# A change to a kernel

A Trainium2 kernel in Tile. Each change is traced through the code before it is run; then its result is given, and at the end why.

## The inputs

From the reference program:

~~~python
kernel_name = 'mk_adj_preln_d2_adj_512_3f3451'
def setup_inputs(seed: int = 0):
    np.random.seed(seed)
    _w = jnp.asarray
    def _rec_inputs():
        import jax
        import jax.numpy as jnp
        _gk = jax.random.key(seed)
        x = -0.0002928 + 1 * jax.random.normal(jax.random.fold_in(_gk, 1), (32, 512, 512), jnp.float32)
        _a = jax.random.bernoulli(jax.random.fold_in(_gk, 2), 0.0078125, (512, 512))
        _af = _a.astype(jnp.float32)
        adj = _af
        return x, adj
    x, adj = _rec_inputs()
    def _L0_gnn_setup():
        import jax, jax.numpy as jnp
        import numpy as np
        B, N, D, H = (4, 2048, 512, 8)
        HD = D // H
        key = jax.random.key(seed)
        ks = jax.random.split(key, 10)
        x = jax.random.normal(ks[0], (B, N, D), dtype=jnp.float32)
        adj = (jax.random.uniform(ks[1], (N, N)) < 0.1).astype(jnp.float32)
        s = 1.0 / np.sqrt(D)
        Wq = jax.random.normal(ks[2], (D, D), dtype=jnp.float32) * s
        Wk = jax.random.normal(ks[3], (D, D), dtype=jnp.float32) * s
        Wv = jax.random.normal(ks[4], (D, D), dtype=jnp.float32) * s
        Wo = jax.random.normal(ks[5], (D, D), dtype=jnp.float32) * s
        bq = jnp.zeros((D,), jnp.float32)
        bk = jnp.zeros((D,), jnp.float32)
        bv = jnp.zeros((D,), jnp.float32)
        bo = jnp.zeros((D,), jnp.float32)
        return {'x': x, 'adj': adj, 'Wq': Wq, 'bq': bq, 'Wk': Wk, 'bk': bk, 'Wv': Wv, 'bv': bv, 'Wo': Wo, 'bo': bo}
    _L0_gnn_all = _L0_gnn_setup()
    _L0_gnn_in = {k: v for k, v in _L0_gnn_all.items() if k in ('Wq', 'bq', 'Wk', 'bk', 'Wv', 'bv', 'Wo', 'bo', )}
    del _L0_gnn_all
    def _L1_gnn_setup():
        import jax, jax.numpy as jnp
        import numpy as np
        ALPHA = 0.2
        key = jax.random.key(seed)
        k0, k1, k2, k3 = jax.random.split(key, 4)
        B, N, C, F = (64, 1024, 512, 512)
        x = jax.random.normal(k0, (B, N, C), dtype=jnp.float32)
        W = jax.random.normal(k1, (C, F), dtype=jnp.float32) * (1.414 / np.sqrt(C + F))
        a = jax.random.normal(k2, (2 * F, 1), dtype=jnp.float32) * (1.414 / np.sqrt(2 * F + 1))
        beta = jnp.ones((1,), dtype=jnp.float32)
        mask = (jax.random.uniform(k3, (N, N)) < 0.3).astype(jnp.float32)
        return {'x': x, 'W': W, 'a': a, 'beta': beta, 'mask': mask}
    _L1_gnn_all = _L1_gnn_setup()
    _L1_gnn_in = {k: v for k, v in _L1_gnn_all.items() if k in ('W', 'a', 'beta', )}
    del _L1_gnn_all
    return {
        "x": x,
        "adj": adj,
        "L0_gnn_Wq": _L0_gnn_in["Wq"],
        "L0_gnn_bq": _L0_gnn_in["bq"],
        "L0_gnn_Wk": _L0_gnn_in["Wk"],
        "L0_gnn_bk": _L0_gnn_in["bk"],
        "L0_gnn_Wv": _L0_gnn_in["Wv"],
        "L0_gnn_bv": _L0_gnn_in["bv"],
        "L0_gnn_Wo": _L0_gnn_in["Wo"],
        "L0_gnn_bo": _L0_gnn_in["bo"],
        "L1_gnn_W": _L1_gnn_in["W"],
        "L1_gnn_a": _L1_gnn_in["a"],
        "L1_gnn_beta": _L1_gnn_in["beta"],
    }
~~~

## The kernel

This version passes the check below.

~~~python
from contextlib import ExitStack
import concourse.bass as bass
import concourse.tile as tile
from concourse import mybir
from concourse.bass import ts
from concourse.masks import make_identity
from concourse._compat import with_exitstack
F32 = mybir.dt.float32
BF16 = mybir.dt.bfloat16
I32 = mybir.dt.int32
AF = mybir.ActivationFunctionType
ALU = mybir.AluOpType
AX = mybir.AxisListType
BY_HAND = {
    mybir.EngineType.PE, mybir.EngineType.DVE, mybir.EngineType.Pool, mybir.EngineType.Activation,
}
P = 128
HD = 64
NEG = -1e9
EPS = 1e-5
ALPHA = 0.2
BIG = 3.0e38
VS = 2.0 ** 60
RMAX = 2.0 ** 60
H = 256
A11, A12, NA22, S1, S2, S3, S4 = range(7)
GAP = (12.0, 14.0, 28.0, 24.0)
GAPS = {0: (14.0, 1.0, 4.0, 24.0), 1: (12.0, 12.0, 2.0, 24.0)}
def product(nc, out, lhsT, rhs, start=True, stop=True, onto=False):
    for s in range(0, out.shape[0], HD):
        nc.tensor.matmul(
            out[s : s + HD], lhsT[:, s : s + HD], rhs, start=start, stop=stop, skip_group_check=onto
        )
def bcast_rows(ap, n):
    return bass.AP(tensor=ap.tensor, offset=ap.offset, ap=[[0, P], [1, n]])
@with_exitstack
def kernel_body(
    ctx: ExitStack,
    tc: tile.TileContext,
    x: bass.AP,
    adj: bass.AP,
    Wq: bass.AP,
    bq: bass.AP,
    Wk: bass.AP,
    bk: bass.AP,
    Wv: bass.AP,
    bv: bass.AP,
    Wo: bass.AP,
    bo: bass.AP,
    W: bass.AP,
    a: bass.AP,
    beta: bass.AP,
    out: bass.AP,
):
    nc = tc.nc
    B, N, D = x.shape
    T = N // P
    C = D // P
    NP = D // P
    const = ctx.enter_context(tc.tile_pool(name="const", bufs=1))
    def ctile(shape, name, dt=F32):
        return const.tile(shape, dt, name=name, tag=name)
    wq, wk, wv, wo = (ctile([P, 7, 2, H], n) for n in ("wq", "wk", "wv", "wo"))
    w1 = ctile([P, C, D], "w1")
    mhalf = ctile([P, T], "mhalf")
    nc.gpsimd.memset(mhalf, -0.5)
    ident = ctile([P, P], "ident")
    make_identity(nc, ident)
    ones = ctile([P, P], "ones")
    nc.gpsimd.memset(ones, 1.0)
    bq_c, bk_c, bv_c = ctile([P, C], "bq_c"), ctile([P, C], "bk_c"), ctile([P, C], "bv_c")
    for dst, src in ((bq_c, bq), (bk_c, bk), (bv_c, bv)):
        nc.gpsimd.dma_start(
            dst, bass.AP(tensor=src.tensor, offset=src.offset, ap=[[1, P], [P, C]]),
            allow_slow_non_contiguous=True,
        )
    beta_b = ctile([P, 1], "beta_b")
    nc.gpsimd.dma_start(beta_b, bcast_rows(beta, 1))
    adjT = ctile([P, T, N], "adjT", BF16)
    nmT = ctile([P, T, N], "nmT", BF16)
    edge8 = ctile([P, N], "edge8")
    wa1_r, wa2_r = ctile([P, D], "wa1_r"), ctile([P, D], "wa2_r")
    c_row = ctile([P, D], "c_row")
    fin = ctile([P, T, 2], "fin")
    dmax = ctile([P, 2, T], "dmax")
    rsum = ctile([P, B, NP], "rsum")
    bad = ctile([P, T], "bad")
    flag = ctile([1, 1], "flag", I32)
    dram = ctx.enter_context(tc.tile_pool(name="dram", bufs=2, space=bass.MemoryType.DRAM))
    def as_row(dst, col, name, mix=False):
        d = dram.tile([N], F32, name=f"row_{name}", tag="row")
        if mix:
            nc.sync.dma_start(d.rearrange("(p t) -> p t", t=T), col)
        else:
            nc.sync.dma_start(d.rearrange("(t p) -> p t", p=P), col, allow_slow_non_contiguous=True)
        nc.sync.dma_start(dst, d.unsqueeze(0).to_broadcast([P, N]))
    def mixed(ap):
        return ap.rearrange("p (q t) -> p t q", t=T)
    nc.vector.memset(fin, 0.0)
    nc.vector.memset(dmax, 0.0)
    fast = ExitStack()
    work = fast.enter_context(tc.tile_pool(name="work", bufs=2))
    psum = fast.enter_context(tc.tile_pool(name="psum", bufs=1, space=bass.MemoryType.PSUM))
    def wtile(shape, name, tag, bufs, dt=F32):
        return work.tile(shape, dt, name=name, tag=tag, bufs=bufs)
    clock = {"pe": 0.0, "dve": 0.0}
    spare, ends = [], []
    def run_spare(i):
        _, ready, cost, fn, _ = spare.pop(i)
        clock["dve"] = max(clock["dve"], ready) + cost
        fn()
    def pe(us):
        clock["pe"] += us
        till = clock["pe"] + 0.4
        while True:
            due = [i for i, (_, t, _) in enumerate(ends) if t <= till]
            fits = [
                (by, i) for i, (_, t, cost, _, by) in enumerate(spare)
                if max(clock["dve"], t) + cost <= till
            ]
            if due:
                ends.pop(due[0])[2]()
            elif fits:
                run_spare(min(fits)[1])
            else:
                return
    def dve(us):
        clock["dve"] = max(clock["dve"], clock["pe"]) + us
    def later(key, wait, by, cost, fn):
        now = max(clock["dve"], clock["pe"])
        spare.append((key, now + wait, cost, fn, now + by))
    def then(key, fn, wait=0.0):
        ends.append((key, clock["dve"] + wait, fn))
    def need(key):
        if any(e[0] == key for e in spare + ends):
            need_(key)
            clock["pe"] = max(clock["pe"], clock["dve"])
    def need_(key):
        while True:
            mine = [i for i, e in enumerate(ends) if e[0] == key]
            todo = [i for i, e in enumerate(spare) if e[0] == key]
            if mine:
                ends.pop(mine[0])[2]()
            elif todo:
                run_spare(todo[0])
            else:
                return
    adj_sb = []
    def load_adj():
        for t in range(T):
            r = wtile([P, N], f"adj_{t}", "at", 4)
            nc.sync.dma_start(r, adj.rearrange("(p t) k -> t p k", t=T)[t])
            adj_sb.append(r)
    def edges():
        e0 = wtile([P, T], "e0", "e0", 1)
        for t in range(T):
            nc.vector.tensor_reduce(e0[:, t : t + 1], adj_sb[t], axis=AX.X, op=ALU.max)
        nc.vector.tensor_scalar(e0, e0, 0.0, HD ** -0.5, op0=ALU.not_equal, op1=ALU.mult)
        as_row(edge8, e0, "e0", mix=True)
    def masks():
        for k, tag in enumerate(("x", "po", "pd", "s")):
            p = psum.tile([P, N], F32, name=f"pa_{k}", tag=tag)
            for t in range(T):
                nc.tensor.transpose(p[:, ts(t, P)], adj_sb[t][:, ts(k, P)], ident)
            nc.scalar.copy(
                adjT[:, k, :].rearrange("p (l t h) -> p t h l", t=T, h=T),
                p.rearrange("p (t h l) -> p t h l", t=T, h=T),
            )
        def mask(k):
            m = wtile([P, N], f"m_{k}", "y", 3)
            nc.vector.tensor_scalar(m, edge8, -(HD ** 0.5), 1.0, op0=ALU.mult, op1=ALU.add)
            m_ = m.rearrange("p (t q) -> p t q", t=T)
            nc.vector.tensor_tensor(m_, mixed(adjT[:, k, :]), m_, op=ALU.max)
            nc.vector.tensor_scalar(nmT[:, k, :], m, -NEG, NEG, op0=ALU.mult, op1=ALU.add)
        def other(t):
            sq = wtile([P, N], f"sq_{t}", "y", 3)
            nc.vector.scalar_tensor_tensor(sq, adj_sb[t], -1.0, adj_sb[t], op0=ALU.add, op1=ALU.mult)
            nc.vector.tensor_reduce(
                bad[:, t : t + 1], sq, axis=AX.X, op=ALU.max, apply_absolute_value=True
            )
        for k in range(T):
            later("nm", 1.0, 5.0, 1.9, lambda k=k: mask(k))
        for t in range(T):
            later("bad", 1.0, 200.0, 1.4, lambda t=t: other(t))
    def load_blocks(w, ap, name, queue):
        a21 = wtile([P, 2, H], f"a21_{name}", "hn", 4)
        for dst, r, c in ((w[:, A11], 0, 0), (w[:, NA22], 1, 1), (a21, 0, 1), (w[:, A12], 1, 0)):
            queue.dma_start(dst, ap[ts(r, H), ts(c, H)].rearrange("(c p) f -> p c f", p=P))
        return a21
    def combine(eng, w, a21, scale=None):
        if scale is not None:
            for t in (w[:, A11], w[:, A12], w[:, NA22], a21):
                eng.tensor_scalar(t, t, scale, 1.0, op0=ALU.mult, op1=ALU.mult)
        eng.tensor_tensor(w[:, S1], a21, w[:, NA22], op=ALU.add)
        eng.tensor_tensor(w[:, S2], w[:, S1], w[:, A11], op=ALU.subtract)
        eng.tensor_tensor(w[:, S3], w[:, A11], a21, op=ALU.subtract)
        eng.tensor_tensor(w[:, S4], w[:, A12], w[:, S2], op=ALU.subtract)
        eng.tensor_scalar(w[:, NA22], w[:, NA22], -1.0, 1.0, op0=ALU.mult, op1=ALU.mult)
    def value_row(a21, bvr):
        nc.gpsimd.dma_start(c_row, bcast_rows(bo, D))
        p = psum.tile([P, D], F32, name="pc", tag="x")
        for c in range(C):
            for o, blocks in enumerate(((wo[:, A11], wo[:, A12]), (a21, wo[:, NA22]))):
                product(
                    nc, p[:, ts(o, H)], bvr[:, c, :], blocks[c // 2][:, c % 2, :],
                    start=c == 0 and o == 0, stop=c == C - 1 and o == 1,
                )
        nc.vector.tensor_add(c_row, c_row, p)
        combine(nc.gpsimd, wo, a21)
    def row_constants():
        wa = wtile([P, 2, C], "wa", "wa", 1)
        def dot(g, c, ar):
            scr = wtile([P, D], f"scr_{g}_{c}", "y", 3)
            nc.vector.tensor_tensor_reduce(
                scr, w1[:, c, :], ar, 1.0, 0.0,
                op0=ALU.mult, op1=ALU.add, accum_out=wa[:, g, c : c + 1],
            )
            if c == C - 1:
                as_row((wa1_r, wa2_r)[g], wa[:, g, :], f"wa{g}")
        for g in range(2):
            ar = wtile([P, D], f"a_{g}", "s1", 1)
            nc.sync.dma_start(ar, bass.AP(tensor=a.tensor, offset=a.offset + g * D, ap=[[0, P], [1, D]]))
            for c in range(C):
                later("wa", 4.0, 60.0, 0.75, lambda g=g, c=c, ar=ar: dot(g, c, ar))
    def stats(src, name, mv):
        st = wtile([P, 6], f"st_{name}", "st", 4)
        nc.vector.bn_stats(st, src)
        nc.vector.bn_aggr(mv, st)
    def root(rstd, mv):
        nc.vector.tensor_scalar_add(rstd, mv[:, :, 1], EPS)
        nc.gpsimd.tensor_tensor(rstd, rstd, mhalf[:, : rstd.shape[1]], op=ALU.pow)
    def load(b):
        xs = []
        for t in range(T):
            r = wtile([P, D], f"x_{b}_{t}", "x", 4)
            (nc.scalar if b == 0 and t % 2 else nc.sync).dma_start(r, x[b, ts(t, P), :])
            xs.append(r)
        return xs
    def norm0(b, xs, wait=30.0, more=10.0):
        mv = wtile([P, T, 2], f"mv0_{b}", "mv0", 2)
        rstd = wtile([P, T], f"rs0_{b}", "rs0", 2)
        def first(t):
            stats(xs[t], f"a{b}_{t}", mv[:, t, :])
            n = T if b else 2
            if (t + 1) % n == 0:
                root(rstd[:, t + 1 - n : t + 1], mv[:, t + 1 - n : t + 1, :])
                for u in range(t + 1 - n, t + 1):
                    later(("x", b), more, more + 5.0, 0.55, lambda u=u: second(u))
        def second(t):
            nc.vector.tensor_scalar(
                xs[t], xs[t], mv[:, t, 0:1], rstd[:, t : t + 1], op0=ALU.subtract, op1=ALU.mult
            )
        for t in range(T):
            later(("x", b), wait, wait + 20.0, 0.95, lambda t=t: first(t))
    def pair(b, name, p, tag, bufs):
        return wtile([P, 2, N], f"{name}_{b}_{p}", tag, bufs)
    def block(pairs, k):
        i, j = divmod(k, 2)
        return pairs[i][:, :, ts(j, H)]
    def combos(b, name, pairs):
        b11, b12, b21, b22 = (block(pairs, k) for k in range(4))
        t2, t3 = (wtile([P, 2, H], f"{name}{i}_{b}", "T", 5) for i in (2, 3))
        nc.gpsimd.tensor_tensor(t3, b22, b12, op=ALU.subtract)
        nc.gpsimd.tensor_tensor(b12, b12, b11, op=ALU.subtract)
        nc.gpsimd.tensor_tensor(t2, b22, b12, op=ALU.subtract)
        return {"b11": b11, "b21": b21, "b22": b22, "t1": b12, "t2": t2, "t3": t3}
    def first_combo(b, name, pair0, eng):
        t1 = wtile([P, 2, H], f"{name}1_{b}", "T", 5)
        eng.tensor_tensor(t1, pair0[:, :, H:], pair0[:, :, :H], op=ALU.subtract)
        return t1
    def other_combos(b, name, pairs, t1):
        b11, b12, b21, b22 = (block(pairs, k) for k in range(4))
        t2, t3 = (wtile([P, 2, H], f"{name}{i}_{b}", "T", 5) for i in (2, 3))
        nc.gpsimd.tensor_tensor(t2, b22, t1, op=ALU.subtract)
        nc.gpsimd.tensor_tensor(t3, b22, b12, op=ALU.subtract)
        return {"b11": b11, "b21": b21, "b22": b22, "t1": t1, "t2": t2, "t3": t3}
    def fourth(b, name, B):
        B["t4"] = wtile([P, 2, H], f"{name}4_{b}", "T", 5)
        nc.gpsimd.tensor_tensor(B["t4"], B["t2"], B["b21"], op=ALU.subtract)
    def turn(b, st):
        xs = st["x"]
        need(("x", b))
        h = [pair(b, "hT", i, "hP", 2) for i in range(2)]
        def turned(p, c):
            for t in range(T):
                nc.tensor.transpose(p[:, ts(t, P)], xs[t][:, ts(c, P)], ident)
        for c, tag in ((2, "po"), (3, "qz")):
            p = psum.tile([P, 1 if c == 2 else 2, N], F32, name=f"pn{c}_{b}", tag=tag)[:, 0, :]
            turned(p, c)
            nc.scalar.activation(h[1][:, c - 2, :], p, AF.Relu)
        p = psum.tile([P, 2, N], F32, name=f"pn0_{b}", tag="s")
        for c in range(2):
            turned(p[:, c, :], c)
        nc.scalar.activation(h[0], p, AF.Relu)
        pe(2.4)
        st["h"] = h
    def seven(name, w, B, tokens, one, two, scale=1.0, more=None):
        def times(p, a, bl, start, onto=False):
            for m in range(2):
                for c in range(2):
                    wb, hb = w[:, a, c, :], B[bl][:, c, :]
                    lhsT, rhs = (hb, wb) if tokens else (wb, hb)
                    product(
                        nc, p[:, ts(m, H)], lhsT[:, ts(m, P)], rhs,
                        start=start and m == 0 and c == 0, stop=m == 1 and c == 1, onto=onto,
                    )
            pe(1.73)
        def tile1(tag):
            return psum.tile([P, N], F32, name=f"{tag}_{name}", tag=tag)
        x_ = tile1("x")
        times(x_, A11, "b11", True)
        y_ = tile1("y")
        nc.scalar.copy(y_, x_)
        yield
        qz = psum.tile([P, 2, N], F32, name=f"qz_{name}", tag="qz")
        z_ = qz[:, 1, :]
        times(qz[:, 0, :], S1, "t1", True)
        q_ = wtile([P, N], f"q5_{name}", "q5", 1)
        nc.scalar.activation(q_, qz[:, 0, :], AF.Copy, scale=scale)
        if more:
            more(q_)
        yield
        times(y_, S2, "t2", False, onto=True)
        nc.scalar.copy(z_, y_)
        yield
        times(x_, A12, "b21", False, onto=True)
        one(0, 0, x_)
        yield
        times(z_, S3, "t3", False, onto=True)
        two(1, 1, z_, q_)
        yield
        times(y_, S4, "b22", False, onto=True)
        two(0, 1, y_, q_)
        yield
        times(z_, NA22, "t4", False, onto=True)
        one(1, 0, z_)
    def halves(p):
        return p[:, 0:H], p[:, H:]
    def proj_q(b, st):
        q = st["qT"] = [wtile([P, N], f"qT_{b}_{f}", "qT", 4) for f in range(C)]
        def one(i, k, p):
            for m, ph in enumerate(halves(p)):
                f = 2 * i + m
                nc.vector.scalar_tensor_tensor(
                    q[f][:, ts(k, H)], ph, bq_c[:, f : f + 1], edge8[:, ts(k, H)],
                    op0=ALU.add, op1=ALU.mult,
                )
                dve(0.4)
        def two(i, k, p, r):
            for m, (ph, rh) in enumerate(zip(halves(p), halves(r))):
                f = 2 * i + m
                qh = q[f][:, ts(k, H)]
                nc.vector.scalar_tensor_tensor(
                    qh, ph, bq_c[:, f : f + 1], rh, op0=ALU.add, op1=ALU.add
                )
                dve(0.4)
                nc.gpsimd.tensor_tensor(qh, qh, edge8[:, ts(k, H)], op=ALU.mult)
        return seven(f"q{b}", wq, st["hT"], False, one, two)
    def proj_k(b, st):
        kT = st["kT"] = [wtile([P, N], f"kT_{b}_{f}", "kT", 4) for f in range(C)]
        def one(i, k, p):
            for m, ph in enumerate(halves(p)):
                f = 2 * i + m
                nc.scalar.activation(
                    kT[f][:, ts(k, H)], ph, AF.Identity, bias=bk_c[:, f : f + 1]
                )
        def two(i, k, p, r):
            for m, (ph, rh) in enumerate(zip(halves(p), halves(r))):
                f = 2 * i + m
                nc.vector.scalar_tensor_tensor(
                    kT[f][:, ts(k, H)], ph, bk_c[:, f : f + 1], rh, op0=ALU.add, op1=ALU.add
                )
                dve(0.4)
        return seven(f"k{b}", wk, st["hT"], False, one, two)
    def quarter(p):
        return p.rearrange("p (t f) -> p t f", t=2)
    def proj_v(b, st):
        v = st["v"] = [pair(b, "v", i, "vP", 2) for i in range(2)]
        def one(i, k, p):
            nc.scalar.copy(v[k][:, :, ts(i, H)], quarter(p))
        def two(i, k, p, r):
            nc.vector.tensor_tensor(v[k][:, :, ts(i, H)], quarter(p), quarter(r), op=ALU.add)
            dve(0.75)
        return seven(f"v{b}", wv, st["hT"], True, one, two)
    held, finished = [], set()
    def release():
        while held:
            held.pop(0)()
    def gap(b, j):
        return GAPS.get(b, GAP)[j]
    def scores(b, j, k, st, tag):
        if tag == "xy":
            ps = [psum.tile([P, N], F32, name=f"ps{s}_{b}_{j}_{k}", tag=tag[s]) for s in range(2)]
        else:
            p = psum.tile([P, 2, N], F32, name=f"ps_{b}_{j}_{k}", tag=tag)
            ps = [p[:, s, :] for s in range(2)]
        for s in range(2):
            rows = slice(s * HD, (s + 1) * HD)
            nc.tensor.matmul(
                ps[s], st["kT"][j][rows, ts(k, P)], st["qT"][j][rows, :], start=True, stop=True
            )
        pe(0.87)
        e = wtile([P, 2, N], f"e_{b}_{j}_{k}", "e", 4)
        if tag == "xy":
            for s in range(2):
                nc.vector.tensor_tensor(e[:, s, :], ps[s], nmT[:, k, :], op=ALU.add)
            dve(1.38)
        else:
            nc.vector.tensor_tensor(
                e, p, nmT[:, k, :].unsqueeze(1).to_broadcast([P, 2, N]), op=ALU.add
            )
            dve(1.2)
        st["e"][j].append(e)
        early = b == 0 and j < 2
        def total(k, e):
            if k == 1:
                st["es"][j] = wtile([P, 2, N], f"es_{b}_{j}", "es", 1)
            one, es = (st["e"][j][0] if k == 1 else st["es"][j]), st["es"][j]
            (nc.gpsimd if early else nc.vector).tensor_tensor(es, one, e, op=ALU.add)
        def rest():
            nc.scalar.activation(e, e, AF.Exp)
            if k and early:
                total(k, e)
            elif k:
                held.append(lambda: later(
                    "es", 2.2 if k < T - 1 else 1.2, gap(b, j) - 6.0 + k, 1.2, lambda: total(k, e)
                ))
                if ((b, j - 1) if j else (b - 1, NP - 1)) in finished or (b, j) == (0, 0):
                    release()
        if k < T - 1:
            rest()
        else:
            then("e", rest)
    def values(b, j, st):
        need("e")
        need("es")
        po = st["po"] = psum.tile([P, N], F32, name=f"po_{b}_{j}", tag="po")
        e, v = st["e"][j], st["v"]
        for k in range(T):
            for s in range(2):
                nc.tensor.matmul(
                    po[s * HD : (s + 1) * HD, :],
                    v[k // 2][:, k % 2, (2 * j + s) * HD : (2 * j + s + 1) * HD],
                    e[k][:, s, :], start=k == 0, stop=k == T - 1,
                )
        pe(3.5)
        if j % 2 == 0:
            st["o"].append(pair(b, "oT", j // 2, "oP", 3))
        nc.scalar.copy(st["o"][j // 2][:, j % 2, :], po)
    def finish(b, j, st):
        need("rd")
        pd = psum.tile([P, N], F32, name=f"pd_{b}_{j}", tag="pd")
        for s in range(2):
            nc.tensor.matmul(
                pd[s * HD : (s + 1) * HD, :], ones[:, :HD], st["es"][j][:, s, :], start=True, stop=True
            )
        pe(0.95)
        o = st["o"][j // 2][:, j % 2, :]
        rd = wtile([P, N], f"rd_{b}_{j}", "rd", 1)
        def divide(k):
            nc.vector.reciprocal(rd[:, ts(k, H)], pd[:, ts(k, H)])
            if k:
                then("rd", rest)
        def rest():
            junk = wtile([P, N], f"rj_{b}_{j}", "rj", 1, BF16)
            nc.scalar.activation(junk, rd, AF.Copy, accum_out=rsum[:, b, j : j + 1])
            nc.gpsimd.tensor_tensor(o, o, rd, op=ALU.mult)
        finished.add((b, j))
        release()
        for k in range(2):
            later("rd", 0.0, gap(b, (j + 1) % NP) + 3.0, 1.7, lambda k=k: divide(k))
    def residual(b, st, i, tag="x1", bufs=3):
        r = pair(b, "x1", i, tag, bufs)
        nc.sync.dma_start(r, x[b, ts(i, H), :].rearrange("(t p) f -> p t f", p=P))
        for t in range(2):
            nc.gpsimd.tensor_tensor(r[:, t, :], r[:, t, :], c_row, op=ALU.add)
        st["x1"].append(r)
    def out_proj(b, st):
        x1 = st["x1"]
        st["mv"] = wtile([P, T, 2], f"mv1_{b}", "mv1", 2)
        st["s12"] = wtile([P, 2, T], f"s12_{b}", "s12", 2)
        st["hn"] = [None] * T
        def add(i, k, p):
            r = x1[k][:, :, ts(i, H)]
            nc.vector.scalar_tensor_tensor(r, quarter(p), 1.0 / VS, r, op0=ALU.mult, op1=ALU.add)
            dve(0.75)
        def one(i, k, p):
            add(i, k, p)
            if i == 1:
                norm1(b, st, (0, 1))
        def two(i, k, p, r):
            add(i, k, p)
            if i == 0:
                norm1(b, st, (2, 3))
        def more(q_):
            for i in (1, 0):
                r = x1[1][:, :, ts(i, H)]
                nc.gpsimd.tensor_tensor(r, r, quarter(q_), op=ALU.add)
        return seven(f"w{b}", wo, st["oT"], True, one, two, 1.0 / VS, more)
    def norm1(b, st, rows):
        key = ("hn", b)
        mv = st["mv"][:, rows[0] : rows[-1] + 1, :]
        rstd = wtile([P, 2], f"rs1_{b}_{rows[0]}", "rs1", 2)
        def first(i):
            t = rows[i]
            stats(st["x1"][t // 2][:, t % 2, :], f"b{b}_{t}", mv[:, i, :])
            if i:
                root(rstd, mv)
                later(key, 2.5, 6.0, 0.4, second)
        def second():
            nb = wtile([P, 2], f"nb_{b}_{rows[0]}", "nb", 2)
            nc.vector.scalar_tensor_tensor(nb, mv[:, :, 0], -1.0, rstd, op0=ALU.mult, op1=ALU.mult)
            def rest(i):
                t = rows[i]
                hn = wtile([P, D], f"hn_{b}_{t}", "hn" if b < B - 1 else "x", 4)
                nc.scalar.activation(
                    hn, st["x1"][t // 2][:, t % 2, :], AF.Relu,
                    bias=nb[:, i : i + 1], scale=rstd[:, i : i + 1],
                )
                st["hn"][t] = hn
                for g, r in ((0, wa1_r), (1, wa2_r)):
                    later(key, 1.2, 10.0, 0.8, lambda t=t, g=g, r=r: third(t, g, r))
            for i in range(2):
                then(key, lambda i=i: rest(i), 1.8 * i)
        def third(t, g, r):
            scr = wtile([P, D], f"scr_{b}_{t}_{g}", "y", 3)
            nc.vector.tensor_tensor_reduce(
                scr, st["hn"][t], r, 1.0, 0.0, op0=ALU.mult, op1=ALU.add,
                accum_out=st["s12"][:, g, t : t + 1],
            )
            st["dots"] += 1
            if st["dots"] == 2 * T:
                logits(b, st)
        for i in range(2):
            later(key, 0.0, 6.0, 0.95, lambda i=i: first(i))
    def logits(b, st):
        s12 = st["s12"]
        row = wtile([P, N], f"s1_{b}", "s1", 1)
        as_row(row, s12[:, 0, :], f"s1_{b}", mix=True)
        def start(k):
            z = wtile([P, N], f"at_{b}_{k}", "at" if b < B - 1 else "qT", 4)
            nc.vector.scalar_tensor_tensor(
                z, row, s12[:, 1, k : k + 1], adjT[:, k, :], op0=ALU.add, op1=ALU.mult
            )
            nc.vector.scalar_tensor_tensor(z, z, ALPHA, z, op0=ALU.mult, op1=ALU.max)
            st["at"].append(z)
            def rest():
                nc.scalar.activation(z, z, AF.Exp)
                if k:
                    later(("at", b), 1.0, 8.0, 0.75, total)
            def total():
                if k == 1:
                    st["as"] = wtile([P, N], f"as_{b}", "as", 1)
                nc.vector.tensor_tensor(st["as"], st["at"][0] if k == 1 else st["as"], z, op=ALU.add)
            then(("at", b), rest)
        for k in range(T):
            later(("at", b), 4.5, 20.0, 1.5, lambda k=k: start(k))
    def diagonal(b, st):
        need(("hn", b))
        need(("at", b))
        pd = psum.tile([P, T, HD], F32, name=f"pe_{b}", tag="x")
        for t in range(T):
            product(nc, pd[:, t, :], mixed(st["as"])[:, t, :], ones[:, :HD], start=True, stop=True)
        pe(0.25)
        bd = wtile([P, T], f"bd_{b}", "bd", 2)
        nc.vector.tensor_scalar(bd, pd[:, :, 0], beta_b, 1.0, op0=ALU.mult, op1=ALU.mult)
        rd = wtile([P, T], f"rd1_{b}", "rd1", 2)
        nc.vector.reciprocal(rd, pd[:, :, 0])
        st["rd1"] = rd
        for k in range(T):
            d = mixed(st["at"][k])[:, k, :]
            nc.vector.scalar_tensor_tensor(d, ident, bd[:, k : k + 1], d, op0=ALU.mult, op1=ALU.add)
        dve(2.0)
        nc.vector.scalar_tensor_tensor(fin, st["mv"], 0.0, fin, op0=ALU.mult, op1=ALU.add)
        nc.vector.tensor_tensor(dmax[:, 0, :], dmax[:, 0, :], pd[:, :, 0], op=ALU.max)
        nc.vector.tensor_tensor(dmax[:, 1, :], dmax[:, 1, :], rd, op=ALU.max)
    def gather(b, c, st):
        p = psum.tile([P, N], F32, name=f"pg_{b}_{c}", tag="xy"[c % 2])
        for k in range(T):
            product(
                nc, p, st["hn"][k][:, ts(c, P)], st["at"][k], start=k == 0, stop=k == T - 1
            )
        pe(3.43)
        if c % 2 == 0:
            st["g"].append(pair(b, "gT", c // 2, "hP", 2))
        g = st["g"][c // 2][:, c % 2, :]
        nc.scalar.copy(g.rearrange("p (t q) -> p t q", t=T), mixed(p))
        st["gT"].append(g)
    def final(b, t, st):
        p = psum.tile([P, D], F32, name=f"py_{b}_{t}", tag="xy"[t % 2])
        for c in range(C):
            product(
                nc, p, st["gT"][c][:, ts(t, P)], w1[:, c, :], start=c == 0, stop=c == C - 1
            )
        pe(3.43)
        r = st["rd1"][:, t : t + 1]
        y = wtile([P, D], f"y_{b}_{t}", "y", 3)
        nc.scalar.activation(y, p, AF.Exp, scale=r)
        nc.vector.tensor_scalar(y, y, 1.0, -1.0, op0=ALU.min, op1=ALU.add)
        nc.vector.scalar_tensor_tensor(y, p, r, y, op0=ALU.mult, op1=ALU.max)
        dve(1.9)
        nc.gpsimd.tensor_tensor(y, y, st["x1"][t // 2][:, t % 2, :], op=ALU.add)
        nc.sync.dma_start(out[b, ts(t, P), :], y)
    states = {}
    def new_state(b):
        states[b] = {
            "x": load(b), "e": [[] for _ in range(NP)], "es": {}, "o": [], "x1": [], "at": [], "g": [], "gT": [],
            "dots": 0,
        }
        norm0(b, states[b]["x"], *((70.0, 4.0) if b > 2 else (20.0, 4.0) if b > 1 else (6.0, 2.0)))
    def unit(b, j):
        s = states.get(b)
        done = (b, j - 1) if j else (b - 1, NP - 1)
        if done[0] in states:
            values(*done, states[done[0]])
        if s is not None and j < NP:
            for k, tag in enumerate(("s", "xy", "qz", "s")):
                scores(b, j, k, s, tag)
    def denominators(b, j):
        done = (b, j - 1) if j else (b - 1, NP - 1)
        if done[0] in states:
            finish(*done, states[done[0]])
    def step(b):
        cur, nxt = states.get(b), states.get(b + 1)
        prev, old = states.get(b - 1), states.get(b - 2)
        def run(pieces):
            for _ in pieces:
                pass
        def V():
            run(proj_v(b, cur))
        def G(cs=range(C)):
            for c in cs:
                gather(b - 2, c, old)
        def Y(ts_=range(T)):
            for t in ts_:
                final(b - 2, t, old)
        def turned():
            turn(b + 1, nxt)
            if b + 2 < B:
                new_state(b + 2)
        def W():
            need("wa")
            need("bad")
            fourth(b - 1, "uT", prev["oT"])
            run(out_proj(b - 1, prev))
            if b == B:
                need_(("hn", b - 1))
        def H_():
            nxt["hT"] = combos(b + 1, "tT", nxt["h"])
        def K():
            fourth(b + 1, "tT", nxt["hT"])
            run(proj_k(b + 1, nxt))
        def U():
            need("rd")
            if b == B:
                prev["oT"] = other_combos(b - 1, "uT", prev["o"], prev["t1"])
            else:
                prev["oT"] = combos(b - 1, "uT", prev["o"])
        def T1():
            cur["t1"] = first_combo(b, "uT", cur["o"][0], nc.gpsimd)
        parts = {
            "V": V, "D": lambda: diagonal(b - 2, old), "G": G, "Y": Y, "N": turned, "W": W,
            "g": lambda: G((0, 1)), "h": lambda: G((2, 3)), "y": lambda: Y((0, 1)), "z": lambda: Y((2, 3)),
            "K": K, "U": U, "H": H_, "r": lambda: residual(b - 1, prev, 0),
            "t": T1, "s": lambda: residual(b, cur, 0), "J": judge,
            "R": lambda: residual(b - 1, prev, 1, *(("e", 4) if b == B else ())),
            "Q": lambda: run(proj_q(b + 1, nxt)),
            "c": lambda: value_row(ao, bvr), "w": row_constants,
        }
        order = {
            0: "0.VNH1.2c.3wK.Q", 1: "0.VUrR1.W2.NH3K.Q", B - 1: "0.VDU1.rGyRW2.z3.st", B: "0DgR.UWhY",
            B + 1: "DGJY",
        }.get(b, "0.VDU1.G2.rYNRWH3.KQ")
        unit_ = 0
        for part in order:
            if part.isdigit():
                unit_ = int(part)
                unit(b, unit_)
            elif part == ".":
                denominators(b, unit_)
            else:
                parts[part]()
        states.pop(b - 2, None)
    def judge():
        ok = wtile([P, T, 6], "ok", "ok", 1)
        nc.vector.tensor_scalar(ok[:, :, 0:2], fin, 0.0, 1.0, op0=ALU.is_equal, op1=ALU.mult)
        nc.vector.tensor_scalar(
            ok[:, :, 2:4], dmax.rearrange("p g t -> p t g"), RMAX, 1.0, op0=ALU.is_le, op1=ALU.mult
        )
        nc.vector.tensor_scalar(ok[:, :, 4], bad, 0.0, 1.0, op0=ALU.is_equal, op1=ALU.mult)
        rm = wtile([P, NP], "rm", "rm", 1)
        nc.vector.tensor_reduce(rm, rsum.rearrange("p b j -> p j b"), axis=AX.X, op=ALU.max)
        nc.vector.tensor_scalar(ok[:, :, 5], rm, RMAX, 1.0, op0=ALU.is_le, op1=ALU.mult)
        okm = wtile([P, 1], "okm", "okm", 1)
        nc.vector.tensor_reduce(okm, ok, axis=AX.XY, op=ALU.min)
        p = psum.tile([1, 1], F32, name="pok", tag="s")
        nc.tensor.matmul(p, okm, ones[:, 0:1], start=True, stop=True)
        nc.vector.tensor_scalar(flag, p, P - 0.5, 1.0, op0=ALU.is_lt, op1=ALU.mult)
    with tc.manual_schedule(engines=BY_HAND):
        nc.scalar.activation(bad, mhalf, AF.Exp)
        new_state(0)
        ak = load_blocks(wk, Wk, "k", nc.scalar)
        load_adj()
        aq = load_blocks(wq, Wq, "q", nc.sync)
        bvr = wtile([P, C, P], "bvr", "as", 1)
        y_ = psum.tile([P, N], F32, name="y_first", tag="y")
        qz = psum.tile([P, 2, N], F32, name="qz_first", tag="qz")
        for _ in range(4):
            for p in (y_, qz[:, 0, :], qz[:, 1, :]):
                for t in range(T):
                    product(nc, p[:, ts(t, P)], ones, ident, start=t == 0, stop=t == T - 1)
        need(("x", 0))
        combine(nc.vector, wk, ak)
        turn(0, states[0])
        t1 = first_combo(0, "tT", states[0]["h"][0], nc.vector)
        states[0]["hT"] = other_combos(0, "tT", states[0]["h"], t1)
        fourth(0, "tT", states[0]["hT"])
        edges()
        nc.vector.tensor_copy(bvr, bv_c.unsqueeze(2).to_broadcast([P, C, P]))
        combine(nc.gpsimd, wq, aq)
        for _ in proj_k(0, states[0]):
            pass
        av = load_blocks(wv, Wv, "v", nc.sync)
        new_state(1)
        ao = load_blocks(wo, Wo, "o", nc.sync)
        nc.sync.dma_start(w1, W.rearrange("(c p) f -> p c f", p=P))
        masks()
        combine(nc.gpsimd, wv, av, VS)
        for _ in proj_q(0, states[0]):
            pass
        need("nm")
        for b in range(B + 2):
            step(b)
    fast.close()
    again = nc.values_load(flag[0:1, 0:1], min_val=0, max_val=1,
                           skip_runtime_bounds_check_because="a comparison")
    with tc.If(again > 0):
        general_path(
            tc, x, adj, out, beta_b, ident, mhalf,
            ((wq, Wq), (wk, Wk), (wv, Wv), (wo, Wo)), w1, (bq_c, bk_c), (bv, bo, a),
        )
def general_path(tc, x, adj, out, beta_b, ident, mhalf, weights, w1, cols, rows):
    nc = tc.nc
    B, N, D = x.shape
    T = N // P
    C = D // P
    plain = []
    for w, ap in weights:
        w = w.rearrange("p a c f -> p (a c f)")[:, : C * D].rearrange("p (c f) -> p c f", c=C)
        nc.sync.dma_start(w, ap.rearrange("(c p) f -> p c f", p=P))
        plain.append(w)
    wq, wk, wv, wo = plain
    bq_c, bk_c = cols
    with ExitStack() as ctx:
        work = ctx.enter_context(tc.tile_pool(name="gwork", bufs=1))
        psum = ctx.enter_context(tc.tile_pool(name="gpsum", bufs=1, space=bass.MemoryType.PSUM))
        def wt(shape, name):
            return work.tile(shape, F32, name="g_" + name, tag="g_" + name)
        def pt(shape, name):
            return psum.tile(shape, F32, name="g_" + name, tag="g_p" + name[:2])
        bv_b, bo_b = wt([P, D], "bv"), wt([P, D], "bo")
        nc.sync.dma_start(bv_b, bcast_rows(rows[0], D))
        nc.sync.dma_start(bo_b, bcast_rows(rows[1], D))
        adj_sb, nmask = wt([P, T, N], "adj"), wt([P, T, N], "nmask")
        nc.sync.dma_start(adj_sb, adj.rearrange("(t p) k -> p t k", p=P))
        nc.vector.tensor_scalar(nmask, adj_sb, -1.0, 1.0, op0=ALU.mult, op1=ALU.add)
        nc.vector.tensor_scalar_mul(nmask, nmask, NEG)
        wa, wa2 = wt([P, 2, C], "wa"), wt([P, C, P], "wa2")
        scr = wt([P, D], "scr")
        for g in range(2):
            ar = wt([P, D], f"ar{g}")
            nc.sync.dma_start(ar, bass.AP(tensor=rows[2].tensor, offset=rows[2].offset + g * D, ap=[[0, P], [1, D]]))
            for c in range(C):
                nc.vector.tensor_tensor_reduce(
                    scr, w1[:, c, :], ar, 1.0, 0.0,
                    op0=ALU.mult, op1=ALU.add, accum_out=wa[:, g, c : c + 1],
                )
        for c in range(C):
            nc.vector.tensor_copy(wa2[:, c, :], wa[:, 1, c : c + 1].to_broadcast([P, P]))
        xt, xn, hT = wt([P, T, D], "x"), wt([P, T, D], "xn"), wt([P, C, N], "hT")
        qT, kT, v = wt([P, C, N], "qT"), wt([P, C, N], "kT"), wt([P, T, D], "v")
        pr, prT, oT = wt([P, T, N], "pr"), wt([P, T, N], "prT"), wt([P, C, N], "oT")
        mv, rstd, st = wt([P, T, 2], "mv"), wt([P, T], "rstd"), wt([P, 6], "st")
        mx, den, s1 = wt([P, T], "mx"), wt([P, T], "den"), wt([P, T], "s1")
        def norm_relu_T():
            for t in range(T):
                nc.vector.bn_stats(st, xt[:, t, :])
                nc.vector.bn_aggr(mv[:, t, :], st)
            nc.vector.tensor_scalar_add(rstd, mv[:, :, 1], EPS)
            nc.gpsimd.tensor_tensor(rstd, rstd, mhalf, op=ALU.pow)
            for t in range(T):
                nc.vector.tensor_scalar(
                    xn[:, t, :], xt[:, t, :], mv[:, t, 0:1], rstd[:, t : t + 1],
                    op0=ALU.subtract, op1=ALU.mult,
                )
            turned(xn, hT, AF.Relu)
        def turned(src, dst, func):
            for k in range(T):
                p = pt([P, N], "tr")
                for t in range(T):
                    nc.tensor.transpose(p[:, ts(t, P)], src[:, t, ts(k, P)], ident)
                nc.scalar.activation(dst[:, k, :], p, func)
        def tok(lhs, w, t):
            p = pt([P, D], "mm")
            for c in range(C):
                nc.tensor.matmul(p, lhs[:, c, ts(t, P)], w[:, c, :], start=c == 0, stop=c == C - 1)
            return p
        with tc.For_i(0, B, 1) as b:
            xb = x[bass.ds(b, 1)].rearrange("o (t p) d -> p (o t) d", p=P)
            nc.sync.dma_start(xt, xb)
            norm_relu_T()
            for f in range(C):
                for w, bias, dst in ((wq, bq_c, qT), (wk, bk_c, kT)):
                    p = pt([P, N], "mm")
                    for c in range(C):
                        nc.tensor.matmul(p, w[:, c, ts(f, P)], hT[:, c, :], start=c == 0, stop=c == C - 1)
                    scale = HD ** -0.5 if dst is qT else 1.0
                    nc.vector.tensor_scalar(
                        dst[:, f, :], p, bias[:, f : f + 1], scale, op0=ALU.add, op1=ALU.mult
                    )
            for t in range(T):
                p = tok(hT, wv, t)
                nc.vector.tensor_add(v[:, t, :], p, bv_b)
            for h in range(D // HD):
                j, s = divmod(h, 2)
                head = slice(s * HD, (s + 1) * HD)
                for t in range(T):
                    p = pt([P, N], "sc")
                    nc.tensor.matmul(p, qT[head, j, ts(t, P)], kT[head, j, :], start=True, stop=True)
                    nc.vector.tensor_tensor_reduce(
                        pr[:, t, :], p, nmask[:, t, :], -1.0, BIG,
                        op0=ALU.add, op1=ALU.min, accum_out=mx[:, t : t + 1],
                    )
                    nc.scalar.activation(
                        pr[:, t, :], pr[:, t, :], AF.Exp, bias=mx[:, t : t + 1], scale=-1.0,
                        accum_out=den[:, t : t + 1],
                    )
                    nc.vector.reciprocal(den[:, t : t + 1], den[:, t : t + 1])
                    nc.vector.tensor_scalar(
                        pr[:, t, :], pr[:, t, :], den[:, t : t + 1], 1.0, op0=ALU.mult, op1=ALU.mult
                    )
                turned(pr, prT, AF.Copy)
                p = pt([P, N], "o")
                for k in range(T):
                    nc.tensor.matmul(
                        p[head, :], v[:, k, ts(h, HD)], prT[:, k, :], start=k == 0, stop=k == T - 1
                    )
                nc.scalar.copy(oT[head, j, :], p[head, :])
            for t in range(T):
                p = tok(oT, wo, t)
                nc.vector.tensor_add(xt[:, t, :], xt[:, t, :], bo_b)
                nc.vector.tensor_add(xt[:, t, :], p, xt[:, t, :])
            norm_relu_T()
            ps2 = pt([P, N], "s2")
            for c in range(C):
                nc.tensor.matmul(ps2, wa2[:, c, :], hT[:, c, :], start=c == 0, stop=c == C - 1)
            for t in range(T):
                p = pt([P, 1], "sc")
                for c in range(C):
                    nc.tensor.matmul(p, hT[:, c, ts(t, P)], wa[:, 0, c : c + 1], start=c == 0, stop=c == C - 1)
                nc.vector.tensor_copy(s1[:, t : t + 1], p)
            for t in range(T):
                e = pr[:, t, :]
                nc.scalar.activation(e, ps2, AF.Identity, bias=s1[:, t : t + 1])
                nc.vector.scalar_tensor_tensor(e, e, ALPHA, e, op0=ALU.mult, op1=ALU.max)
                nc.vector.tensor_tensor_reduce(
                    e, e, adj_sb[:, t, :], 1.0, -BIG,
                    op0=ALU.mult, op1=ALU.max, accum_out=mx[:, t : t + 1],
                )
                nc.vector.tensor_scalar_mul(mx[:, t : t + 1], mx[:, t : t + 1], -1.0)
                nc.scalar.activation(
                    e, e, AF.Exp, bias=mx[:, t : t + 1], accum_out=den[:, t : t + 1]
                )
                nc.vector.reciprocal(den[:, t : t + 1], den[:, t : t + 1])
                p = tok(hT, w1, t)
                nc.scalar.copy(v[:, t, :], p)
            turned(pr, prT, AF.Copy)
            for t in range(T):
                p = pt([P, D], "o")
                for k in range(T):
                    nc.tensor.matmul(p, prT[:, k, ts(t, P)], v[:, k, :], start=k == 0, stop=k == T - 1)
                nc.vector.tensor_scalar(
                    xn[:, t, :], v[:, t, :], beta_b, 1.0, op0=ALU.mult, op1=ALU.mult
                )
                y = xn[:, t, :]
                nc.vector.scalar_tensor_tensor(
                    y, p, den[:, t : t + 1], y, op0=ALU.mult, op1=ALU.add
                )
                nc.vector.tensor_scalar_min(scr, y, 0.0)
                nc.scalar.activation(scr, scr, AF.Exp)
                nc.vector.scalar_tensor_tensor(y, y, 0.0, xt[:, t, :], op0=ALU.max, op1=ALU.add)
                nc.vector.scalar_tensor_tensor(y, scr, -1.0, y, op0=ALU.add, op1=ALU.add)
            nc.sync.dma_start(out[bass.ds(b, 1)].rearrange("o (t p) d -> p (o t) d", p=P), xn)
_INS = [
    "x", "adj", "L0_gnn_Wq", "L0_gnn_bq", "L0_gnn_Wk", "L0_gnn_bk", "L0_gnn_Wv", "L0_gnn_bv",
    "L0_gnn_Wo", "L0_gnn_bo", "L1_gnn_W", "L1_gnn_a", "L1_gnn_beta",
]
_OUTS = [((32, 512, 512), "float32")]
def kernel(**inputs):
    import numpy as _np
    import concourse.bacc as _bacc
    import concourse.tile as _tile
    from concourse import mybir as _mybir
    from concourse.bass_utils import run_bass_kernel_spmd as _run
    nc = _bacc.Bacc("TRN2", target_bir_lowering=False, num_devices=1)
    arrays, args = {}, []
    for name in _INS:
        a = _np.ascontiguousarray(inputs[name])
        arrays[f"in_{name}_dram"] = a
        args.append(nc.dram_tensor(f"in_{name}_dram", a.shape, _mybir.dt.from_np(a.dtype), kind="ExternalInput").ap())
    for i, (shape, dtype) in enumerate(_OUTS):
        dt = _mybir.dt.from_np(_np.dtype(dtype))
        args.append(nc.dram_tensor(f"out_{i}_dram", shape, dt, kind="ExternalOutput").ap())
    with _tile.TileContext(nc) as tc:
        kernel_body(tc, *args)
    r = _run(nc, [arrays], core_ids=[0])
    got = tuple(r.results[0][f"out_{i}_dram"] for i in range(len(_OUTS)))
    return got[0]
~~~

## The check

Each version is built for the chip and then run in the instruction-level simulator with its race detector on. The run must end, and the outputs must be finite and agree with the reference within bounds. A version can fail by a data race, a semaphore race, a deadlock, NaN or inf, wrong values, a read of memory that it has not written, or a refusal by the build. The simulator fills memory that was never written with NaN and refuses most reads of bytes that still belong to an earlier tile. Tile gives a tile its slot at its first write; tiles of one tag take their slots in the order in which the code first writes them, while other ready work may be reordered; a deadlock over slots is found when the kernel is built.

## Change 1, to the kernel above

~~~diff
--- before.py
+++ after.py
@@ -104,6 +104,7 @@
     def wtile(shape, name, tag, bufs, dt=F32):
         return work.tile(shape, dt, name=name, tag=tag, bufs=bufs)
     clock = {"pe": 0.0, "dve": 0.0}
+    at_ends = [True]
     spare, ends = [], []
     def run_spare(i):
         _, ready, cost, fn, _ = spare.pop(i)
@@ -132,10 +133,11 @@
     def then(key, fn, wait=0.0):
         ends.append((key, clock["dve"] + wait, fn))
     def need(key):
-        if any(e[0] == key for e in spare + ends):
-            need_(key)
+        waits = at_ends[0] and key not in ("e", "es") and any(e[0] == key for e in spare + ends)
+        run_all(key)
+        if waits:
             clock["pe"] = max(clock["pe"], clock["dve"])
-    def need_(key):
+    def run_all(key):
         while True:
             mine = [i for i, e in enumerate(ends) if e[0] == key]
             todo = [i for i, e in enumerate(spare) if e[0] == key]
@@ -149,23 +151,25 @@
     def load_adj():
         for t in range(T):
             r = wtile([P, N], f"adj_{t}", "at", 4)
-            nc.sync.dma_start(r, adj.rearrange("(p t) k -> t p k", t=T)[t])
+            nc.sync.dma_start(r, adj[ts(t, P), :])
             adj_sb.append(r)
+    def turn_adj(k):
+        p = psum.tile([P, N], F32, name=f"pa_{k}", tag=("po", "pd", "s")[k % 3])
+        for t in range(T):
+            nc.tensor.transpose(p[:, ts(t, P)], adj_sb[t][:, ts(k, P)], ident)
+        nc.scalar.copy(mixed(adjT[:, k, :]), p.rearrange("p (t q) -> p t q", t=T))
+        pe(0.5)
     def edges():
-        e0 = wtile([P, T], "e0", "e0", 1)
-        for t in range(T):
-            nc.vector.tensor_reduce(e0[:, t : t + 1], adj_sb[t], axis=AX.X, op=ALU.max)
-        nc.vector.tensor_scalar(e0, e0, 0.0, HD ** -0.5, op0=ALU.not_equal, op1=ALU.mult)
-        as_row(edge8, e0, "e0", mix=True)
+        one = wtile([P, P], "one", "rj", 1, BF16)
+        nc.vector.memset(one, 1.0)
+        p = psum.tile([P, N], F32, name="pe8", tag="pd")
+        for k in range(T):
+            nc.tensor.matmul(p, one, adjT[:, k, :], start=k == 0, stop=k == T - 1)
+        nc.vector.tensor_scalar(
+            edge8.rearrange("p (t q) -> p t q", t=T), mixed(p), 0.0, HD ** -0.5,
+            op0=ALU.not_equal, op1=ALU.mult,
+        )
     def masks():
-        for k, tag in enumerate(("x", "po", "pd", "s")):
-            p = psum.tile([P, N], F32, name=f"pa_{k}", tag=tag)
-            for t in range(T):
-                nc.tensor.transpose(p[:, ts(t, P)], adj_sb[t][:, ts(k, P)], ident)
-            nc.scalar.copy(
-                adjT[:, k, :].rearrange("p (l t h) -> p t h l", t=T, h=T),
-                p.rearrange("p (t h l) -> p t h l", t=T, h=T),
-            )
         def mask(k):
             m = wtile([P, N], f"m_{k}", "y", 3)
             nc.vector.tensor_scalar(m, edge8, -(HD ** 0.5), 1.0, op0=ALU.mult, op1=ALU.add)
@@ -179,9 +183,10 @@
                 bad[:, t : t + 1], sq, axis=AX.X, op=ALU.max, apply_absolute_value=True
             )
         for k in range(T):
-            later("nm", 1.0, 5.0, 1.9, lambda k=k: mask(k))
+            mask(k)
+            dve(1.9)
         for t in range(T):
-            later("bad", 1.0, 200.0, 1.4, lambda t=t: other(t))
+            later("bad", 45.0, 200.0, 1.4, lambda t=t: other(t))
     def load_blocks(w, ap, name, queue):
         a21 = wtile([P, 2, H], f"a21_{name}", "hn", 4)
         for dst, r, c in ((w[:, A11], 0, 0), (w[:, NA22], 1, 1), (a21, 0, 1), (w[:, A12], 1, 0)):
@@ -411,7 +416,7 @@
             )
             dve(1.2)
         st["e"][j].append(e)
-        early = b == 0 and j < 2
+        early = (b, j) == (0, 1)
         def total(k, e):
             if k == 1:
                 st["es"][j] = wtile([P, 2, N], f"es_{b}_{j}", "es", 1)
@@ -425,7 +430,7 @@
                 held.append(lambda: later(
                     "es", 2.2 if k < T - 1 else 1.2, gap(b, j) - 6.0 + k, 1.2, lambda: total(k, e)
                 ))
-                if ((b, j - 1) if j else (b - 1, NP - 1)) in finished or (b, j) == (0, 0):
+                if b > 1 or ((b, j - 1) if j else (b - 1, NP - 1)) in finished or (b, j) == (0, 0):
                     release()
         if k < T - 1:
             rest()
@@ -631,9 +636,9 @@
         def G(cs=range(C)):
             for c in cs:
                 gather(b - 2, c, old)
-        def Y(ts_=range(T)):
+        def Y(ts_=range(T), g=b - 2):
             for t in ts_:
-                final(b - 2, t, old)
+                final(g, t, states[g])
         def turned():
             turn(b + 1, nxt)
             if b + 2 < B:
@@ -643,8 +648,13 @@
             need("bad")
             fourth(b - 1, "uT", prev["oT"])
             run(out_proj(b - 1, prev))
-            if b == B:
-                need_(("hn", b - 1))
+        def W1():
+            fourth(b - 2, "uT", old["oT"])
+            old["pieces"] = out_proj(b - 2, old)
+            for _ in range(3):
+                next(old["pieces"])
+        def W2():
+            run(old["pieces"])
         def H_():
             nxt["hT"] = combos(b + 1, "tT", nxt["h"])
         def K():
@@ -660,18 +670,19 @@
             cur["t1"] = first_combo(b, "uT", cur["o"][0], nc.gpsimd)
         parts = {
             "V": V, "D": lambda: diagonal(b - 2, old), "G": G, "Y": Y, "N": turned, "W": W,
-            "g": lambda: G((0, 1)), "h": lambda: G((2, 3)), "y": lambda: Y((0, 1)), "z": lambda: Y((2, 3)),
-            "K": K, "U": U, "H": H_, "r": lambda: residual(b - 1, prev, 0),
-            "t": T1, "s": lambda: residual(b, cur, 0), "J": judge,
+            "(": W1, ")": W2, "y": lambda: Y((0, 1)), "z": lambda: Y((2, 3), b - 3),
+            "K": K, "U": U, "H": H_, "r": lambda: residual(b - 1, prev, 0, *(("e", 4) if b == B else ())),
+            "t": T1, "J": judge,
             "R": lambda: residual(b - 1, prev, 1, *(("e", 4) if b == B else ())),
             "Q": lambda: run(proj_q(b + 1, nxt)),
             "c": lambda: value_row(ao, bvr), "w": row_constants,
         }
         order = {
-            0: "0.VNH1.2c.3wK.Q", 1: "0.VUrR1.W2.NH3K.Q", B - 1: "0.VDU1.rGyRW2.z3.st", B: "0DgR.UWhY",
+            0: "0.V1.NH2c.3wK.Q", 1: "0.VUrR1.W2.NH3K.Q", B - 1: "0.VDU1.rG2.yR3.t", B: "0(rR.)UWzDGY",
             B + 1: "DGJY",
         }.get(b, "0.VDU1.G2.rYNRWH3.KQ")
         unit_ = 0
+        at_ends[0] = b < 2 or b >= B - 1
         for part in order:
             if part.isdigit():
                 unit_ = int(part)
@@ -680,7 +691,7 @@
                 denominators(b, unit_)
             else:
                 parts[part]()
-        states.pop(b - 2, None)
+        states.pop(b - 3, None)
     def judge():
         ok = wtile([P, T, 6], "ok", "ok", 1)
         nc.vector.tensor_scalar(ok[:, :, 0:2], fin, 0.0, 1.0, op0=ALU.is_equal, op1=ALU.mult)
@@ -715,20 +726,20 @@
         t1 = first_combo(0, "tT", states[0]["h"][0], nc.vector)
         states[0]["hT"] = other_combos(0, "tT", states[0]["h"], t1)
         fourth(0, "tT", states[0]["hT"])
-        edges()
         nc.vector.tensor_copy(bvr, bv_c.unsqueeze(2).to_broadcast([P, C, P]))
         combine(nc.gpsimd, wq, aq)
-        for _ in proj_k(0, states[0]):
-            pass
+        for i, _ in enumerate(proj_k(0, states[0])):
+            if 0 < i < T + 1:
+                turn_adj(i - 1)
         av = load_blocks(wv, Wv, "v", nc.sync)
         new_state(1)
         ao = load_blocks(wo, Wo, "o", nc.sync)
         nc.sync.dma_start(w1, W.rearrange("(c p) f -> p c f", p=P))
+        edges()
         masks()
         combine(nc.gpsimd, wv, av, VS)
         for _ in proj_q(0, states[0]):
             pass
-        need("nm")
         for b in range(B + 2):
             step(b)
     fast.close()
~~~

### Trace

1. The hunks in order.
- `at_ends` is added. `need` now moves the `pe` clock only under `waits`, and `need_` becomes `run_all`.
- `load_adj` reads rows `ts(t, P)`.
- `turn_adj(k)` uses PSUM tags po, pd, s, po. `edges` becomes a bf16 matmul into tag pd, with `one` in tag "rj".
- `masks` emits `mask(k)` at once, and the "bad" wait becomes 45.
- `early` is only (0,1), and `release` also fires for b > 1.
- `Y` takes a graph index g, and `W` loses its final `need_`. `W1`/`W2` split `out_proj(b - 2)`; "s" goes; "r" may use tag "e".
- The orders of steps 0, B-1 and B change, and states are popped at b-3.
- In the prologue, `turn_adj` sits inside `proj_k(0)`, and `edges` comes later.

2. Is the adjacency layout the same? Now `adj_sb[t][p]` is node t*128+p. The transpose puts node t*128+q at column t*128+q, and `mixed(adjT)` stores it at q*4+t. Before, node h*128+l*4+t went to l*16+t*4+h, which is q*4+h with q = l*4+t. The two agree.

3. Does every `turn_adj` run? `seven` yields six times, so i = 0..5, and `0 < i < T + 1` gives k = 0, 1, 2, 3. `edges()` follows the loop, so all four slices of `adjT` are written first.

4. `edge8`: ones(128x128).T @ adjT sums over the source nodes into one 512-column fp32 bank, started at k=0 and stopped at k=3. Both operands are bf16. `mixed(p)` as (t q) gives natural node order, as the old row did. VectorE may read PSUM, and here it is the only tensor input. `edge8` is written before `masks` and `proj_q(0)` read it.

5. `need("nm")` is gone. No item with key "nm" is queued any more, so nothing is left unflushed.

6. Can a total for b > 1 be emitted before the `finish` that frees the single "es" slot? After score k=1, with `pe` clock P, the DVE clock is at least P+1.38. The item is ready at P+3.58 and would end at P+4.78, while `till` at k=3 is only P+2.14. It cannot run there. The following "." calls `finish`, which issues its matmuls before `pe(0.95)`. Each digit for b > 1 that calls `scores` is followed by ".". The early write stays behind the reader.

7. Graph 0: es_0_1 is written on GpSimd during unit 1, before finish(0,0) is emitted, so its write waits for PE. Does a DVE instruction in that span need a later GpSimd result? `norm0(1)` is the candidate, because N now follows unit 1. With clock 0 at `new_state(1)`, `first(0)` and `first(1)` end at 10.4 and 12.15. In V, `first(2)` and `first(3)` run near 21, and the four `second` calls between 23.6 and 26.1. Unit 1 begins at about 27.7. They are all emitted before it, and scores(0,1) needs no later GpSimd work to reach finish(0,0).

8. Step B-1, b = 31: "0.VDU1.rG2.yR3.t". There is no W in it now. out_proj(30) moves to step 32, "0(rR.)UWzDGY". What stays alive across that move?
- Tag "x1", 3 slots: x1_29_0, x1_29_1, x1_30_0 at r. "y" emits finals 0 and 1, which are the last readers of x1_29_0, and then R takes its slot. This fits.
- Tag "T", 5 slots: uT3_30, uT2_30, uT1_31, uT4_30, uT2_31. Then uT3_31 comes after ")". This fits.
- Tag "hP", 2 slots: gT_29 is read by z before G of step 32. `states[29]` is kept, since step 31 pops 28.
- Tag "oP", 3 slots, remains to be counted.

9. Counting "oP": `if j % 2 == 0: st["o"].append(pair(b, "oT", j // 2, "oP", 3))`. U in step 31 runs `combos(30, "uT", prev["o"])`. That returns b11 and t1 as views of oT_30_0, and b21 and b22 as views of oT_30_1. Both pairs stay live until out_proj(30) has read them.
- Unit 1 of step 31 calls values(31,0) and takes oT_31_0. Live: oT_30_0, oT_30_1, oT_31_0, which is three.
- Unit 3 of step 31 calls values(31,2). j=2 is even, so it takes oT_31_1, a fourth tile on three slots.

In a middle step, "0.VDU1.G2.rYNRWH3.KQ" has W before 3, so the two pairs of b-1 are read out by then. The old step 31, "0.VDU1.rGyRW2.z3.st", also had W before 3. The new string has none.

10. Could any of the three be released in another way? oT_30_0 is read by `times(x_, A11, "b11", True)` and `times(qz[:, 0, :], S1, "t1", True)`. oT_30_1 is read by `fourth` and by the b21 and b22 products. All of these are emitted only in "(" and ")" of step 32. oT_31_0 is read by T1 at the end of step 31 and by U in step 32. So no slot is free at the first write of oT_31_1, `nc.scalar.copy(st["o"][j // 2][:, j % 2, :], po)`.

11. Does that wait close a cycle? Activation and PE are in `BY_HAND`, so each takes its instructions in code order; the Trainium skill's page on PSUM also calls ScalarE's queue strict FIFO.
- ScalarE stops at the copy of po_31_2. Behind it stand the exps of e_31_3_0..3.
- In unit 0 of step 32, PE reaches values(31,3). Its matmuls read those exps, and they also need the one-buffer PSUM tag "po", whose holder po_31_2 is freed only by the blocked copy.
- The b11 and t1 products that would free oT_30_0 stand behind values(31,3) on PE, since "(" comes after "0".

ScalarE waits for PE, and PE waits for ScalarE. The cycle depends on no timing or clock estimate, since the parts are in a fixed order.

12. The remaining places, briefly. residual(31) in tag "e" takes slots of e_31_3, whose readers values(31,3) and the flushed totals come earlier, so it adds no cycle. `fourth(30)` reads oT_30_1, which is still intact. as_31 comes well after D: its dots and the 4.5 wait put it over 10 us after W, while z takes 6.9 us.

13. Weighing: layout, masks, es order and the x1, T and hP tags close. The "oP" tag does not: four live pairs on three slots, with the release behind a PE instruction that needs the blocked ScalarE copy. This is certain on every schedule and is met when slots are assigned, before any value is computed. The forecast is a deadlock found by the build.

Verdict before the run: it deadlocks (chance of passing: 3 in 100).

### Result

The version deadlocked.

~~~text
DeadlockException: Deadlock detected!
Tile oT_31_1_23985 (needed by I-23986, InstTensorCopy from kernel.py::454) is waiting for a slot of tag 'oP' of pool 'work' (bufs=3); all of that tag's slots are held by oT_30_0_23062, oT_30_1_23409, oT_31_0_23810.
Tile x1_31_0_24079 (needed by I-24080, InstDMACopy from kernel.py::479) is waiting for a slot of tag 'e' of pool 'work' (bufs=4); all of that tag's slots are held by e_31_3_0_23990, e_31_3_1_23997, e_31_3_2_24004, e_31_3_3_24010.
If the tiles on a line above must be live at the same time, raise bufs= for their tag or give some of them another tag.
  line 925, in kernel: with _tile.TileContext(nc) as tc:
~~~

## Trying a fix

Steps 9 to 11 found it: oT_31_1 finds the three "oP" slots held by oT_30_0, oT_30_1 and oT_31_0; the line for x1_31_0 on "e" follows from it. The repair must supply a fourth place without moving out_proj(30) back: the "x1" slot of x1_29_0, freed by "y".

~~~diff
--- before.py
+++ after.py
@@ -451,5 +451,5 @@
         pe(3.5)
         if j % 2 == 0:
-            st["o"].append(pair(b, "oT", j // 2, "oP", 3))
+            st["o"].append(pair(b, "oT", j // 2, "x1" if (b, j) == (B - 1, 2) else "oP", 3))
         nc.scalar.copy(st["o"][j // 2][:, j % 2, :], po)
     def finish(b, j, st):
@@ -673,5 +673,5 @@
             "(": W1, ")": W2, "y": lambda: Y((0, 1)), "z": lambda: Y((2, 3), b - 3),
             "K": K, "U": U, "H": H_, "r": lambda: residual(b - 1, prev, 0, *(("e", 4) if b == B else ())),
-            "t": T1, "J": judge,
+            "t": T1, "J": judge, "s": lambda: residual(b - 2, old, 1, "e", 4),
             "R": lambda: residual(b - 1, prev, 1, *(("e", 4) if b == B else ())),
             "Q": lambda: run(proj_q(b + 1, nxt)),
@@ -679,5 +679,5 @@
         }
         order = {
-            0: "0.V1.NH2c.3wK.Q", 1: "0.VUrR1.W2.NH3K.Q", B - 1: "0.VDU1.rG2.yR3.t", B: "0(rR.)UWzDGY",
+            0: "0.V1.NH2c.3wK.Q", 1: "0.VUrR1.W2.NH3K.Q", B - 1: "0.VDU1.rG2.y3.t", B: "0s(rR.)UWzDGY",
             B + 1: "DGJY",
         }.get(b, "0.VDU1.G2.rYNRWH3.KQ")
~~~

At unit 3 of step 31, "x1" holds x1_29_1, x1_30_0 and oT_31_1, and "oP" holds three pairs. x1_30_1 moves to "e" after values(31,3); with both x1_31 pairs that makes three of four slots, and all waits point to earlier code. No byte of SBUF is added; a fourth "oP" slot would cost 4096 bytes per partition. The remaining risk is a fault in the later part of step 32 or in the new masks that the deadlock hid. Chance of passing: 83 in 100.

The patched version passed the check.

The run confirms that the build finds slots for every tile and that the outputs agree; the patched version was not run on a chip. The patch cures the fault for the check and keeps the split projection. It gives up the early load of x1_30_1, now coded after values(31,3). An untested alternative is to code finals 2 and 3 of graph 29 before unit 3, which frees a "hP" slot for oT_31_1; the letter "z" as now defined would take graph 28 in step 31, so its index would have to change too. No hunk was run alone.

## Why change 1 failed

A new tile of a tag needs a free slot, or one whose holder's last use can still run. When every holder's last use stands behind the blocked write in the order that `manual_schedule` fixes, or behind an engine that waits for it, no order exists. The slot count comes from the message, and the order from the code under `manual_schedule`. Before the change, W stood ahead of unit 3 and read out the older pairs.

On a chip. The build stops while the instructions are being ordered, so no program exists and nothing reaches a chip.

The trace in hindsight. The forecast of a deadlock was right, and by the right cause. Steps 9 to 11 decided it, and the three holders that step 9 counted are those of the message.

Step 12 held that residual(31) in tag "e" adds no cycle of its own. The message lists that wait, but it went away with the first, although the patched version puts one more pair into "e".

The patched version keeps the new adjacency layout, the matmul in `edges`, the earlier release for b > 1, the lone `early` case and the split projection. Its pass agrees with the closings of steps 2 to 7 and with the "T" and "hP" counts of step 8. As for the "x1" count of step 8, the slot that "y" frees now goes to oT_31_1 in place of x1_30_1.

To carry over. When a hand-ordered step string moves the consumer of a rotating tag past a later unit, list the live tiles of that tag at each first write and compare with `bufs`. Then check whether the last use that would release a slot stands behind the blocked instruction, on its own engine or through another engine that waits for it.
